# A change to a kernel

A Trainium2 kernel in raw Bass. Each change is traced through the code before it is run; then its result is given, and at the end why.

## The inputs

From the reference program:

~~~python
kernel_name = 'mk_flamingo_gated_d2_seqx_r4_ae9ca8'
~~~

The reference program's inputs, by name, type and shape:

~~~text
x: float32 [32, 100, 512]
ctx_2048: float32 [32, 361, 512]
mask_BxSx4224_bf0: bool [32, 100, 1056]
g_xattn: float32 [2]
g_ffn: float32 [2]
L0_xattn_decay: float32 []
L0_xattn_W_in: float32 [512, 512]
L0_xattn_b_in: float32 [512]
L0_xattn_W_out: float32 [512, 512]
L0_xattn_b_out: float32 [512]
L0_xattn_gamma: float32 [512]
L0_xattn_beta: float32 [512]
L0_ffn_gate_w: float32 [16, 512]
L0_ffn_w_gate: float32 [16, 512, 352]
L0_ffn_w_up: float32 [16, 512, 352]
L0_ffn_w_down: float32 [16, 352, 512]
L0_ffn_ws_gate: float32 [512, 704]
L0_ffn_ws_up: float32 [512, 704]
L0_ffn_ws_down: float32 [704, 512]
L1_xattn_wq: float32 [512, 512]
L1_xattn_wk: float32 [512, 512]
L1_xattn_wv: float32 [512, 512]
L1_xattn_wo: float32 [512, 512]
L1_ffn_gate_w: float32 [2048, 512]
L1_ffn_up_w: float32 [2048, 512]
L1_ffn_down_w: float32 [512, 2048]
~~~

## The kernel

This version passes the check below. Parts that the changes do not touch are left out, as marked.

~~~python
from contextlib import ExitStack
import concourse.bass as bass
from concourse import mybir
F32 = mybir.dt.float32
BF16 = mybir.dt.bfloat16
U32 = mybir.dt.uint32
I32 = mybir.dt.int32
ALU = mybir.AluOpType
ACT = mybir.ActivationFunctionType
AX = mybir.AxisListType
P = 128
B, S, D = 32, 100, 512
# ... lines 13 to 18 left out
E, I, CAP = 16, 352, 256
# ... lines 20 to 27 left out
HI, LO = 0, 1
PAIRS = [(HI, HI), (HI, LO), (LO, HI)]
class Steps:
    def __init__(self, eng, sem):
        self.eng, self.sem, self.n, self.base = eng, sem, 0, 0
# ... lines 33 to 119 left out
def summary_phase(nc, g, ctx, g_xattn, g_ffn, decay, W_in, b_in, W_out, b_out,
# ... lines 121 to 123 left out
    with ExitStack() as es:
        def sb(name, shape, dt=F32):
            return es.enter_context(nc.sbuf_tensor(name, shape, dt))
        def sem(name):
            return nc.alloc_semaphore(f"summary_{name}")
# ... lines 129 to 161 left out
        with nc.Block() as block:
# ... lines 163 to 211 left out
                def part(t, k):
                    pool.wait_ge(round_done, t + 1)
                    if later(t, 2):
                        pool.wait_ge(wT_ps, 2 * t - 2)
                    pool.tensor_tensor(blocks(dq[k][:, :, :].rearrange("p a n -> p (a n)")),
                                       blocks(wr[k][:, :, :].rearrange("p a n -> p (a n)")),
                                       wide(scale[k][:, :], MXB), ALU.mult).then_inc(dq_done, 1)
                repeat(pool, Steps(pool, None), 16, part, unroll=2)
            @block.scalar
            def _(act):
# ... lines 222 to 224 left out
                def keep_four(t):
                    act.wait_ge(four_ps, t)
                    act.activation(sumT[0][:, :, bass.ds(2 * t - 4, 4)],
                                   bank[3][:, 0:DC * 4].rearrange("p (c b) -> p c b", c=DC), ACT.Copy
                                   ).then_inc(four_kept, 2)
                def part(t, k):
                    if k == 0 and later(t, 2):
                        keep_four(t)
                    if k == 1:
                        act.wait_ge(row_mm, 2 * t + 2)
                        if later(t, 2):
                            act.wait_ge(four_ps, t - 1)
                        act.activation(four[:, :], bank[0][0:4, :], ACT.Copy).then_inc(four_out, 2)
                    for n in range(2):
                        act.wait_ge(wT_ps, 2 * t + n + 1)
                        act.activation((g["gateT"], g["upT"])[n][:, HI, :, bass.ds(t * P, P)],
                                       bank[1 + n][:, :].rearrange("p (c i) -> p c i", c=DC),
                                       ACT.Copy).then_inc(wT_hi, 1)
                    if isinstance(t, int) and t == 14:
                        for n in range(8):
                            act.wait_ge(sq_ps, n + 1)
                            act.activation(WT[n // 4][:, n % 4, :], bank[4 + n % 4][:, :], ACT.Copy
                                           ).then_inc(sq_ev, 1)
# ... lines 248 to 250 left out
                act.activation(sumT[1][:, :, :], bank[5][:, 0:DC * B].rearrange("p (c b) -> p c b", c=DC),
                               ACT.Copy).then_inc(fin_act, 1)
            @block.vector
            def _(dve):
# ... lines 255 to 275 left out
                def low(t):
                    for n in range(2):
                        dve.wait_ge(wT_hi, 2 * t + n + 1)
                        w = (g["gateT"], g["upT"])[n]
                        dve.tensor_tensor(w[:, LO, :, bass.ds(t * P, P)],
                                          bank[1 + n][:, :].rearrange("p (c i) -> p c i", c=DC),
                                          w[:, HI, :, bass.ds(t * P, P)], ALU.subtract).then_inc(wT_lo, 1)
                def part(t, k):
                    dve.wait_ge(wst_in[k], t * 16 + (32 if k == 0 else 16))
                    if later(t, 2):
                        dve.wait_ge(dq_done, t - 1)
                    flat, r, m = (v[:, :, :].rearrange("p a n -> p (a n)") for v in (wstage[k], wr[k], wm))
                    mx_scales(dve, st, flat, amax[:, :], scale[k][:, :], inv[:, :])
                    mx_round(dve, st, flat, inv[:, :], r, m)
                    dve.tensor_tensor(r, r, m, ALU.subtract).then_inc(round_done, 1)
                    if later(t, 1):
                        low(t - 1)
                    dve.wait_ge(round_done, t + 1)
# ... lines 294 to 323 left out
                def part(t, k):
                    if k == 0 and later(t, 2):
                        turn_four(t)
                    for i in range(2):
                        pe.wait_ge(row_a[2 * k + i], t * 16 + (32 if k == 0 else 16))
                        m = 2 * k + i
                        for r, (_, rows) in enumerate(CT):
                            ins = pe.matmul(bank[0][0:4, :], wcol[0:rows, r, m, :], crow[m][0:rows, r, :],
                                            start=m == 0 and r == 0, stop=m == 3 and r == 2)
                        ins.then_inc(row_mm, 1)
                    pe.wait_ge(dq_done, t + 1)
                    for n in range(2):
                        if later(t, 1):
                            pe.wait_ge(wT_lo, 2 * t - 1 + n)
                        for c in range(DC):
                            ins = pe.transpose(bank[1 + n][:, c * P:(c + 1) * P], dq[k][:, n, c * P:(c + 1) * P],
                                               ident[:, :])
                        ins.then_inc(wT_ps, 1)
                    if isinstance(t, int) and t == 14:
                        squares()
# ... lines 344 to 382 left out
def last_of(t, count):
    return isinstance(t, int) and t == count - 1
def route_phase(nc, g, x_f, gamma, beta, gate_w, ws_gate, ws_up, ws_down, x1_d, xs_d, pick_d, slots_d):
# ... lines 386 to 390 left out
    with ExitStack() as es:
        def sb(name, shape, dt=F32):
            return es.enter_context(nc.sbuf_tensor(name, shape, dt))
        def sem(name):
            return nc.alloc_semaphore(f"route_{name}")
# ... lines 396 to 400 left out
        before, ones = sb("before", [P, P], BF16), sb("ones", [P, P], BF16)
# ... lines 402 to 440 left out
        def routes(t):
            return not last_of(t, NG + 1)
# ... lines 443 to 446 left out
        def raw_parts(n):
            if n < 2:
                return [(raw[:, 0:DC * IS].rearrange("p (c i) -> p c i", c=DC),
                         [(gs, us)[n][:, h, :, :] for h in (HI, LO)])]
            tail = IS - 5 * P
            return [(raw[:, 0:5 * D].rearrange("p (c d) -> p c d", c=5), [ds_[:, h, 0:5, :] for h in (HI, LO)]),
                    (raw[0:tail, 5 * D:6 * D], [ds_[0:tail, h, 5, :] for h in (HI, LO)])]
        with nc.Block() as block:
            @block.sync
            def _(sp):
# ... lines 457 to 469 left out
                def part(t, _):
                    if shares(t):
                        if later(t, 2):
                            sp.wait_ge(xr_out, t * 16 - 16)
                        sp.dma_start(xr[:, :, :], x1of[:, bass.ds(t * GT - GT, GT), :]).then_inc(xr_in, 16)
                    if routes(t):
                        sp.wait_ge(x1_done, t + 1)
                        sp.dma_start(x1of[:, bass.ds(t * GT, GT), :], x[:, :, :]).then_inc(x1_out, 16)
                        sp.wait_ge(x1_out, t * 16 + 16)
                        if not last_of(t, NG):
                            sp.wait_ge(xn_done, t + 1)
                            sp.dma_start(x[:, :, :], rowsof[:, bass.ds(t * GT + GT, GT), :]).then_inc(x_in, 16)
                        sp.wait_ge(sidx_done, t + 1)
                        sp.dma_start(pickof[:, bass.ds(t * GT, GT), :], pick[:, :, :]).then_inc(pick_out, 16)
                    if shares(t):
                        sp.wait_ge(xr_done, t * GT)
                        sp.dma_start(xsof[:, bass.ds(t * GT - GT, GT), :], xr[:, :, :]).then_inc(xr_out, 16)
# ... lines 487 to 490 left out
            def _(pool):
# ... lines 492 to 516 left out
                def part(t, _):
# ... lines 518 to 529 left out
                    pool.tensor_tensor(rows[:, :, LO, :], y[:, :, :], rows[:, :, HI, :],
# ... lines 531 to 543 left out
            def _(act):
                act.wait_ge(gw_ps, 1)
                act.activation(gwT[:, HI, :, :], bank[7][:, 0:DC * E].rearrange("p (c e) -> p c e", c=DC),
                               ACT.Copy).then_inc(gw_hi, 1)
                for n in range(3):
                    act.wait_ge(raw_in, n * 32 + 32)
                    for src, (high, _) in raw_parts(n):
                        ins = act.activation(high, src, ACT.Copy)
# ... lines 552 to 559 left out
                def hidden_hi(t, q):
# ... lines 561 to 566 left out
                    act.activation(hT[0:n, HI, m, t0 * P:(t0 + tn) * P], hs[q % 2][0:n, 0:tn * P], ACT.Copy
                                   ).then_inc(hT_hi, 1)
                def part(t, _):
                    if shares(t):
                        silu(t, 0)
                        for q in range(NQ):
                            if q < NQ - 1:
                                silu(t, q + 1)
                            hidden_hi(t, q)
                    if routes(t):
                        for j in range(GT):
                            act.wait_ge(xT_ps, t * GT + j + 1)
                            act.activation(xT[:, j, HI, :, :].rearrange("p c q -> p (c q)"), bank[TURN[j]][:, :],
                                           ACT.Copy).then_inc(xT_hi, 1)
                        if later(t, 1):
                            act.wait_ge(scattered, t * (GT * 32))
                        act.activation(rows[:, :, HI, :], y[:, :, :], ACT.Copy).then_inc(rows_hi, 1)
                        act.wait_ge(nmax_done, t + 1)
                        for j in range(GT):
                            ins = act.activation(probs[:, j, :], bank[7][:, j * E:(j + 1) * E], ACT.Exp,
                                                 bias=nmax[:, j:j + 1], accum_out=esum[:, j:j + 1])
                        ins.then_inc(exp_done, 1)
                repeat(act, Steps(act, None), NG + 1, part, head=2, tail=1)
            @block.vector
            def _(dve):
                st = Steps(dve, dve_c)
                dve.wait_ge(gw_hi, 1)
                dve.tensor_tensor(gwT[:, LO, :, :], bank[7][:, 0:DC * E].rearrange("p (c e) -> p c e", c=DC),
                                  gwT[:, HI, :, :], ALU.subtract).then_inc(gw_lo, 1)
                def hidden_lo(t, q):
                    (t0, tn), m, (_, n) = chunk(q)
                    dve.wait_ge(hT_hi, t * NQ - NQ + q + 1)
                    dve.tensor_tensor(hT[0:n, LO, m, t0 * P:(t0 + tn) * P], hs[q % 2][0:n, 0:tn * P],
# ... lines 600 to 640 left out
                def part(t, _):
# ... lines 642 to 686 left out
                    for j in range(GT):
                        dve.wait_ge(xT_hi, t * GT + j + 1)
                        dve.tensor_tensor(xT[:, j, LO, :, :].rearrange("p c q -> p (c q)"), bank[TURN[j]][:, :],
# ... lines 690 to 822 left out
                            pe.wait_ge(xT_hi, t * GT + j + 1)
                            pe.wait_ge(xT_lo, t * GT + j + 1)
                            if j == 0:
                                if later(t, 1):
                                    pe.wait_ge(exp_done, t)
                                else:
                                    pe.wait_ge(gw_lo, 1)
                            n = 0
                            for c in range(DC):
                                for a, w in PAIRS:
                                    ins = pe.matmul(bank[7][:, j * E:(j + 1) * E], xT[:, j, a, c, :],
                                                    gwT[:, w, c, :], start=n == 0, stop=n == 11)
                                    n += 1
                        ins.then_inc(logit_ps, 1)
                    if shares(t):
                        for j in range(3):
                            down(t, j)
                    if routes(t):
                        pe.wait_ge(picks_done, t + 1)
                        at = slice(RANK, RANK + GT * E)
                        pe.matmul(bank[7][:, at], before[:, :], picks[:, :, :].rearrange("p j e -> p (j e)"),
                                  start=True, stop=False)
                        pe.matmul(bank[7][:, at], ones[:, :], counts[:, 0:GT, :].rearrange("p j e -> p (j e)"),
                                  start=False, stop=True).then_inc(rank_ps, 1)
                    if shares(t):
                        for j in range(3, GT):
                            down(t, j)
                repeat(pe, Steps(pe, None), NG + 1, part, head=2, tail=1)
def expert_phase(nc, g, w_gate, w_up, w_down, down2, squares, slots_d, eout_d):
    ident, identb, bank, downT = g["ident"], g["identb"], g["bank"], g["downT"]
    wT = g["wT"]
    with ExitStack() as es:
        def sb(name, shape, dt=F32):
            return es.enter_context(nc.sbuf_tensor(name, shape, dt))
        def sem(name):
            return nc.alloc_semaphore(f"expert_{name}")
        gu_raw = sb("gu_raw", [P, 2, DC, I])
        down_raw = sb("down_raw", [P, 3, D])
        gu = [sb(f"gu{k}", [P, 2, 2, DC, I], BF16) for k in range(2)]
        dn = sb("dn", [P, 2, 3, D], BF16)
        xs = sb("xs", [P, 2, 2, D], BF16)
        xsT = [sb(f"xsT{k}", [P, 2, DC, CAP], BF16) for k in range(2)]
        act_g = [sb(f"act_g{k}", [P, CAP]) for k in range(2)]
        h = [sb(f"h{k}", [P, CAP]) for k in range(2)]
        hT = sb("hT", [P, 2, 3, CAP], BF16)
        eo = [sb(f"eo{k}", [P, D]) for k in range(2)]
        wstage = sb("estage", [P, D])
        wr = sb("er", [P, D])
        wm, dq = sb("em", [P, D]), sb("edq", [P, D])
        wscale = sb("escale", [P, D // MXB])
        wamax, winv = sb("eamax", [P, D // MXB]), sb("einv", [P, D // MXB])
        wst_in = sem("wst_in")
        square = sb("esquare", [P, D])
        sq_in = sem("sq_in")
        sq_ps, sq_hi, sq_lo = sem("sq_ps"), sem("sq_hi"), sem("sq_lo")
        dve_c, round_done, dq_done, wT_ps, wT_hi, wT_lo = (sem(n) for n in (
            "dve_c", "round_done", "dq_done", "wT_ps", "wT_hi", "wT_lo"))
        downv = down2.rearrange("(p r) (a n) -> p (r a) n", r=4, n=D)
        gu_in, down_in = sem("gu_in"), sem("down_in")
        xs_in = sem("xs_in")
        gu_hi, gu_lo, dn_hi, dn_lo = sem("gu_hi"), sem("gu_lo"), sem("dn_hi"), sem("dn_lo")
        xs_ps, xsT_done, xsT_done_v = sem("xs_ps"), sem("xsT_done"), sem("xsT_done_v")
        gu_ps, silu_done, h_done, hT_hi, hT_lo = (sem(n) for n in (
            "gu_ps", "silu_done", "h_done", "hT_hi", "hT_lo"))
        out_ps, eo_done = sem("out_ps"), sem("eo_done")
        eo_out = [sem(f"eo_out{k}") for k in range(2)]
        with nc.Block() as block:
            @block.sync
            def _(sp):
                def load_xs(t):
                    sp.dma_start(xs[:, :, :, :].rearrange("p s h d -> p s (h d)"),
                                 slots_d[bass.ds(t * CAP, CAP), :].rearrange("(s p) d -> p s d", p=P)
                                 ).then_inc(xs_in, 16)
                def load_w(t):
                    for n, w in enumerate((w_gate, w_up)):
                        sp.dma_start(gu_raw[:, n, :, :],
                                     w[bass.ds(t, 1), :, :].rearrange("a (c p) i -> p (a c) i", p=P)
                                     ).then_inc(gu_in, 16)
                def load_down(t):
                    rows = w_down[bass.ds(t, 1), :, :].rearrange("a i d -> (a i) d")
                    sp.dma_start(down_raw[:, 0:2, :], rows[0:256, :].rearrange("(c p) d -> p c d", p=P)
                                 ).then_inc(down_in, 16)
                    sp.dma_start(down_raw[0:I - 256, 2, :], rows[256:I, :]).then_inc(down_in, 16)
                def load_mx(t):
                    sp.dma_start(wstage[:, :], downv[:, bass.ds(t, 1), :].rearrange("p a n -> p (a n)")
                                 ).then_inc(wst_in, 16)
                def load_squares(t):
                    for n, w in enumerate(squares):
                        sp.dma_start(square[n * 32:n * 32 + 32, :], w[bass.ds(t * 32, 32), :]
                                     ).then_inc(sq_in, 16)
                load_w(0)
                load_xs(0)
                load_down(0)
                load_mx(0)
                load_squares(0)
                sp.wait_ge(xs_ps, 2)
# ... lines 919 to 926 stand in the diff
                        load_down(t + 1)
                    if not isinstance(t, int) or t < E - 2:
                        sp.wait_ge(xs_ps, 2 * t + 4)
                        load_xs(t + 2)
                    if later(t, 1):
                        sp.wait_ge(sq_ps, t)
                        load_squares(t)
                    if not last_of(t, E):
                        sp.wait_ge(round_done, t + 1)
                        load_mx(t + 1)
                    for s in range(2):
                        sp.wait_ge(eo_done, 2 * t + s + 1)
                        sp.dma_start(eout_d[bass.ds(t * CAP + s * P, P), :], eo[s][:, :]).then_inc(eo_out[s], 16)
                repeat(sp, Steps(sp, None), E, part, unroll=2, tail=2)
                for s in range(2):
                    sp.wait_ge(eo_out[s], E * 16)
            @block.gpsimd
            def _(pool):
                def part(t, _):
                    pool.wait_ge(dn_hi, t + 1)
                    pool.tensor_tensor(dn[:, LO, 0:2, :], down_raw[:, 0:2, :], dn[:, HI, 0:2, :], ALU.subtract)
                    pool.tensor_tensor(dn[0:I - 256, LO, 2, :], down_raw[0:I - 256, 2, :],
                                       dn[0:I - 256, HI, 2, :], ALU.subtract).then_inc(dn_lo, 1)
                    pool.wait_ge(round_done, t + 1)
                    if later(t, 1):
                        pool.wait_ge(wT_ps, t)
                    pool.tensor_tensor(blocks(dq[:, :]), blocks(wr[:, :]), wide(wscale[:, :], MXB),
                                       ALU.mult).then_inc(dq_done, 1)
# ... lines 955 to 965 stand in the diff
                        act.wait_ge(out_ps, 2 * t)
                    act.activation(dn[:, HI, 0:2, :], down_raw[:, 0:2, :], ACT.Copy)
                    act.activation(dn[0:I - 256, HI, 2, :], down_raw[0:I - 256, 2, :], ACT.Copy
                                   ).then_inc(dn_hi, 1)
                def mx_hi(t):
                    act.wait_ge(wT_ps, t + 1)
                    act.activation(downT[:, HI, bass.ds(t, 1), :, :].rearrange("p a c i -> p (a c) i"),
                                   bank[6][:, :].rearrange("p (c i) -> p c i", c=DC), ACT.Copy).then_inc(wT_hi, 1)
                def squares_hi(t):
# ... lines 975 to 989 stand in the diff
                            act.wait_ge(h_done, 3 * t + m - 1)
                        act.activation(act_g[(k + m) % 2][0:rows, :], bank[(k + m) % 2][0:rows, 0:CAP], ACT.Silu
                                       ).then_inc(silu_done, 1)
                        act.wait_ge(h_done, 3 * t + m + 1)
# ... lines 994 to 1001 stand in the diff
                            act.wait_ge(eo_out[s], t * 16)
                        act.activation(eo[s][:, :], bank[4 + s][:, :], ACT.Copy).then_inc(eo_done, 1)
                        if s == 0 and later(t, 1):
                            mx_hi(t - 1)
                            squares_hi(t - 1)
                    if not last_of(t, E):
                        split_down(t + 1)
                repeat(act, Steps(act, None), E, part, unroll=2, tail=2)
                mx_hi(E - 1)
                squares_hi(E - 1)
            @block.vector
            def _(dve):
                st = Steps(dve, dve_c)
                def mx_low(t):
                    dve.wait_ge(wT_hi, t + 1)
                    lo, hi = (downT[:, h, bass.ds(t, 1), :, :].rearrange("p a c i -> p (a c) i") for h in (LO, HI))
                    dve.tensor_tensor(lo, bank[6][:, :].rearrange("p (c i) -> p c i", c=DC), hi,
                                      ALU.subtract).then_inc(wT_lo, 1)
                def squares_low(t):
                    dve.wait_ge(sq_hi, t + 1)
                    lo, hi = (wT[:, h, :, :, bass.ds(t * 32, 32)].rearrange("p c n i -> p (c n) i")
                              for h in (LO, HI))
                    dve.tensor_tensor(lo, bank[7][:, :].rearrange("p (a i) -> p a i", i=32), hi,
                                      ALU.subtract).then_inc(sq_lo, 1)
                def mx_piece(t, k, n):
                    if n == 0:
                        dve.wait_ge(wst_in, t * 16 + 16)
                        if later(t, 1):
                            dve.wait_ge(dq_done, t)
                        mx_scales(dve, st, wstage[:, :], wamax[:, :], wscale[:, :], winv[:, :])
                    if n == 1:
# ... lines 1033 to 1052 stand in the diff
                            dve.wait_ge(hT_hi, 3 * t + m - 1)
                            dve.wait_ge(hT_lo, 3 * t + m - 1)
                        dve.tensor_tensor(h[(k + m) % 2][0:rows, :], act_g[(k + m) % 2][0:rows, :],
                                          bank[(k + m) % 2][0:rows, CAP:2 * CAP], ALU.mult).then_inc(h_done, 1)
                        mx_piece(t, k, m)
                        dve.wait_ge(hT_hi, 3 * t + m + 1)
                        if later(t, 1):
                            dve.wait_ge(out_ps, 2 * t)
# ... lines 1061 to 1067 stand in the diff
                    dve.wait_ge(round_done, t + 1)
                repeat(dve, st, E, part, unroll=2, tail=2)
                mx_low(E - 1)
                squares_low(E - 1)
            @block.tensor
            def _(pe):
                def turn(t, k):
                    pe.wait_ge(xs_in, t * 16 + 16)
                    for s in range(2):
                        if later(t, 1):
                            pe.wait_ge((xsT_done, xsT_done_v)[s], t)
                        for q in range(2 * DC):
                            ins = pe.transpose(bank[2 + s][:, q * 64:(q + 1) * 64].bitcast(BF16),
                                               xs[:, s, q // DC, (q % DC) * P:(q % DC + 1) * P], identb[:, :])
                        ins.then_inc(xs_ps, 1)
                def mx_turn(t):
                    pe.wait_ge(dq_done, t + 1)
                    if later(t, 1):
                        pe.wait_ge(wT_lo, t)
                    for c in range(DC):
                        ins = pe.transpose(bank[6][:, c * P:(c + 1) * P], dq[:, c * P:(c + 1) * P], ident[:, :])
                    ins.then_inc(wT_ps, 1)
                def turn_squares(t, k):
                    pe.wait_ge(sq_in, t * 64 + 64)
                    if later(t, 1):
                        pe.wait_ge(sq_lo, t)
                    for c in range(DC):
                        ins = pe.transpose(bank[7][:, c * P:(c + 1) * P], square[:, c * P:(c + 1) * P],
                                           ident[:, :])
                    ins.then_inc(sq_ps, 1)
                turn(0, 0)
# ... lines 1099 to 1106 stand in the diff
                        for u in range(2):
                            n = 0
                            for c in range(DC):
                                for a, w in PAIRS:
                                    ins = pe.matmul(bank[(k + m) % 2][0:rows, u * CAP:(u + 1) * CAP],
                                                    gu[k][:, w, u, c, i0:i0 + rows], xsT[k][:, a, c, :],
                                                    start=n == 0, stop=n == 11)
                                    n += 1
                        ins.then_inc(gu_ps, 1)
                    if not last_of(t, E):
                        turn(t + 1, 1 - k)
                    if later(t, 1):
                        mx_turn(t - 1)
                        turn_squares(t - 1, 1 - k)
                    pe.wait_ge(hT_hi, 3 * t + 3)
                    pe.wait_ge(hT_lo, 3 * t + 3)
                    pe.wait_ge(dn_lo, t + 1)
                    for s in range(2):
                        if later(t, 1):
                            pe.wait_ge(eo_done, 2 * t + s - 1)
                        n = 0
                        for c, (_, rows) in enumerate(IC):
                            for a, w in PAIRS:
                                ins = pe.matmul(bank[4 + s][:, :], hT[0:rows, a, c, s * P:(s + 1) * P],
                                                dn[0:rows, w, c, :], start=n == 0, stop=n == 8)
                                n += 1
                        ins.then_inc(out_ps, 1)
                repeat(pe, Steps(pe, None), E, part, unroll=2, tail=2)
                mx_turn(E - 1)
                turn_squares(E - 1, 1)
def attention_phase(nc, g, ctx, xs_d, pick_d, eout_d, x2_d, x3_d):
    ident, gains, bank, wT = g["ident"], g["gains"], g["bank"], g["wT"]
    WQ, WK, WV, WO = range(4)
    NB = 4
    GR = B // NB
    SCALE = float(D) ** -0.5
    KEYS = CTX + S
    VC = CT + [(CTX, S)]
    with ExitStack() as es:
        def sb(name, shape, dt=F32):
            return es.enter_context(nc.sbuf_tensor(name, shape, dt))
        def sem(name):
            return nc.alloc_semaphore(f"attention_{name}")
        crow = [sb(f"arow{k}", [P, 3, D]) for k in range(2)]
        V = sb("V", [P, 2, 3, D], BF16)
        Vn = [sb(f"Vn{k}", [S, 2, D], BF16) for k in range(2)]
        KT = sb("KT", [P, 2, DC, CTX], BF16)
        xin = [sb(f"xin{k}", [S, D]) for k in range(NB)]
        pick = [sb(f"apick{k}", [S, 4], U32) for k in range(NB)]
        fetched = sb("fetched", [S, 2, D])
        xres = [sb(f"xres{k}", [S, D]) for k in range(2)]
        xn = sb("axn", [S, NB, D])
        xgT = sb("xgT", [P, 2, DC, NB * S], BF16)
        qT, nkT = sb("qT", [P, 2, DC, NB * S], BF16), sb("nkT", [P, 2, DC, NB * S], BF16)
        prob = sb("prob", [S, KEYS + LAST - S])
# ... lines 1162 to 1190 left out
        with nc.Block() as block:
            @block.sync
            def _(sp):
# ... lines 1194 to 1199 left out
                def send_x2(t, i):
# ... lines 1201 to 1204 left out
                    if not last_of(t, GR):
# ... lines 1206 to 1213 left out
                def part(t, _):
                    for i in range(NB):
                        b, k = t * NB + i, i % 2
                        if normed_at(t, i):
                            send_x2(*normed_at(t, i))
                        sp.wait_ge(x3_done, b + 1)
                        sp.dma_start(x3_d[bass.ds(b * S, S), :], xres[k][:, :]).then_inc(x3_out[k], 16)
                        if not (last_of(t, GR) and i >= 2):
                            sp.wait_ge(x3_out[k], dma_count(b, k))
                            load_xres(b + 2, k)
# ... lines 1224 to 1227 left out
            def _(pool):
# ... lines 1229 to 1236 left out
                def values(b, k):
                    pool.wait_ge(v_hi, b + 1)
                    pool.tensor_tensor(V[:, LO, 0:2, :], crow[k][:, 0:2, :], V[:, HI, 0:2, :], ALU.subtract)
                    pool.tensor_tensor(V[0:LAST, LO, 2, :], crow[k][0:LAST, 2, :], V[0:LAST, HI, 2, :],
# ... lines 1241 to 1259 left out
                def part(t, _):
                    for i in range(NB):
                        if normed_at(t, i):
                            norm(t * NB + i + NB + 1)
                            if normed_at(t, i, 1):
                                fetch(*normed_at(t, i, 1))
                        if not (last_of(t, GR) and i == NB - 1):
                            values(t * NB + i + 1, (i + 1) % 2)
                repeat(pool, st, GR, part, tail=2)
            @block.scalar
            def _(act):
# ... lines 1271 to 1275 left out
                def keys_hi(b, chunks):
                    for c in chunks:
# ... lines 1278 to 1280 left out
                        act.activation(KT[:, HI, c, :], bank[1 + c % 2][:, 0:CTX], ACT.Copy).then_inc(kT_hi, 1)
                def rows_hi(t):
                    for i in range(NB):
                        act.wait_ge(x_ps, t * NB + i + 1)
                        act.activation(xgT[:, HI, :, i * S:(i + 1) * S],
                                       bank[1 + i % 2][:, 0:DC * S].rearrange("p (c s) -> p c s", c=DC),
                                       ACT.Copy).then_inc(xg_hi, 1)
                def project_hi(t):
                    for q in range(8):
                        act.wait_ge(qk_ps, t * 8 + q + 1)
                        act.activation((qT, nkT)[q // DC][:, HI, q % DC, :], bank[(3, 5)[q % 2]][:, 0:NB * S],
                                       ACT.Copy).then_inc(qk_hi, 1)
                def new_values_hi(b, k):
                    act.wait_ge(vn_ps, b + 1)
                    act.activation(Vn[k][:, HI, :], bank[3][0:S, :], ACT.Copy).then_inc(vn_hi, 1)
                def values_hi(b, k):
# ... lines 1297 to 1299 left out
                    act.activation(V[:, HI, 0:2, :], crow[k][:, 0:2, :], ACT.Copy)
                    act.activation(V[0:LAST, HI, 2, :], crow[k][0:LAST, 2, :], ACT.Copy).then_inc(v_hi, 1)
                def attended_hi(b):
# ... lines 1303 to 1305 left out
                    act.activation(oT[:, HI, :, :].rearrange("p c s -> p (c s)"), bank[6][:, 0:DC * S],
                                   ACT.Copy).then_inc(oT_hi, 1)
# ... lines 1308 to 1315 left out
                def part(t, _):
                    for i in range(NB):
# ... lines 1318 to 1323 left out
                        if i == NB - 1 and not last_of(t, GR):
# ... lines 1325 to 1327 left out
                        if not (last_of(t, GR) and i == NB - 1):
# ... lines 1329 to 1331 left out
                        if i == NB - 1 and not last_of(t, GR):
# ... lines 1333 to 1336 left out
                        act.activation(pT[:, HI, 0:2, :].rearrange("p c s -> p (c s)"), bank[4][:, 0:2 * S], ACT.Copy)
                        act.activation(pT[0:LAST, HI, 2:4, :].rearrange("p c s -> p (c s)"),
                                       bank[4][0:LAST, 2 * S:4 * S], ACT.Copy).then_inc(pT_hi, 1)
                        if not (last_of(t, GR) and i >= 2):
# ... lines 1341 to 1345 left out
                        act.activation(o[:, :], bank[5][0:S, :], ACT.Copy, scale=rinv[:, k:k + 1]).then_inc(o_done, 1)
                        if not (last_of(t, GR) and i == NB - 1):
# ... lines 1348 to 1351 left out
            def _(dve):
# ... lines 1353 to 1374 left out
                def keys_lo(b, chunks):
                    for c in chunks:
                        dve.wait_ge(kT_hi, b * DC + c + 1)
                        dve.tensor_tensor(KT[:, LO, c, :], bank[1 + c % 2][:, 0:CTX], KT[:, HI, c, :],
                                          ALU.subtract).then_inc(kT_lo, 1)
                def rows_lo(t):
                    for i in range(NB):
                        dve.wait_ge(xg_hi, t * NB + i + 1)
                        dve.tensor_tensor(xgT[:, LO, :, i * S:(i + 1) * S],
                                          bank[1 + i % 2][:, 0:DC * S].rearrange("p (c s) -> p c s", c=DC),
                                          xgT[:, HI, :, i * S:(i + 1) * S], ALU.subtract).then_inc(xg_lo, 1)
                def project_lo(t):
                    for q in range(8):
                        dve.wait_ge(qk_hi, t * 8 + q + 1)
                        w = (qT, nkT)[q // DC]
                        dve.tensor_tensor(w[:, LO, q % DC, :], bank[(3, 5)[q % 2]][:, 0:NB * S],
                                          w[:, HI, q % DC, :], ALU.subtract).then_inc(qk_lo, 1)
                def new_values_lo(b, k):
                    dve.wait_ge(vn_hi, b + 1)
                    dve.tensor_tensor(Vn[k][:, LO, :], bank[3][0:S, :], Vn[k][:, HI, :],
                                      ALU.subtract).then_inc(vn_lo, 1)
                def attended_lo(b):
                    dve.wait_ge(oT_hi, b + 1)
                    dve.tensor_tensor(oT[:, LO, :, :].rearrange("p c s -> p (c s)"), bank[6][:, 0:DC * S],
# ... lines 1399 to 1411 left out
                def part(t, _):
                    for i in range(NB):
# ... lines 1414 to 1422 left out
                        if i == NB - 1 and not last_of(t, GR):
# ... lines 1424 to 1426 left out
                        if not (last_of(t, GR) and i == NB - 1):
# ... lines 1428 to 1430 left out
                        if i == NB - 1 and not last_of(t, GR):
# ... lines 1432 to 1437 left out
                        dve.tensor_tensor(pT[:, LO, 0:2, :].rearrange("p c s -> p (c s)"), bank[4][:, 0:2 * S],
                                          pT[:, HI, 0:2, :].rearrange("p c s -> p (c s)"), ALU.subtract)
                        dve.tensor_tensor(pT[0:LAST, LO, 2:4, :].rearrange("p c s -> p (c s)"),
# ... lines 1441 to 1451 left out
            def _(pe):
# ... lines 1453 to 1519 left out
                def part(t, _):
                    for i in range(NB):
# ... lines 1522 to 1538 left out
                        if i == NB - 1 and not last_of(t, GR):
# ... lines 1540 to 1543 left out
                        if not (last_of(t, GR) and i == NB - 1):
# ... lines 1545 to 1548 left out
                        if i == NB - 1 and not last_of(t, GR):
# ... lines 1550 to 1563 left out
                        if i == NB - 1 and not last_of(t, GR):
# ... lines 1565 to 1583 left out
def mx_phase(nc, g, x3_d, out_f):
# ... lines 1585 to 1587 left out
    with ExitStack() as es:
        def sb(name, shape, dt=F32):
            return es.enter_context(nc.sbuf_tensor(name, shape, dt))
        def sem(name):
            return nc.alloc_semaphore(f"mx_{name}")
# ... lines 1593 to 1614 left out
        with nc.Block() as block:
# ... lines 1616 to 1622 left out
                def part(t, k):
                    if not isinstance(t, int) or t < NT - 2:
                        sp.wait_ge(xn_done, t + 1)
                        load(xin, t + 2, k, xin_in)
                    sp.wait_ge(y_done, t + 1)
                    sp.dma_start(out_f[bass.ds(t * P, P), :], xres[k][:, :]).then_inc(out_sent[k], 16)
                    if not isinstance(t, int) or t < NT - 2:
                        sp.wait_ge(out_sent[k], dma_count(t, k))
                        load(xres, t + 2, k, xres_in)
# ... lines 1632 to 1635 left out
            def _(pool):
# ... lines 1637 to 1649 left out
                def part(t, _):
                    if not last_of(t, NT):
                        rows(t + 1)
                    for j in range(2):
                        q = 2 * t + j
                        pool.wait_ge(hround_done, q + 1)
                        if later(t, 1) or j:
                            pool.wait_ge(hT_ps, 2 * q)
                        pool.tensor_tensor(blocks(hq[:, :]), blocks(hr[:, :]), wide(hscale[:, :], MXB),
                                           ALU.mult).then_inc(hdq_done, 1)
                repeat(pool, st, NT, part, tail=1)
            @block.scalar
            def _(act):
                def rows_hi(t, k):
                    act.wait_ge(x_ps, t + 1)
                    act.activation(xqT[k][:, HI, :, :].rearrange("p c s -> p (c s)"), bank[7][:, :],
                                   ACT.Copy).then_inc(xq_hi, 1)
                def hidden_hi(q):
                    for v in range(2):
                        act.wait_ge(hT_ps, 2 * q + v + 1)
                        act.activation(hT[:, HI, 4 * v:4 * v + 4, :].rearrange("p c s -> p (c s)"),
                                       bank[4 + v][:, :], ACT.Copy).then_inc(hT_hi, 1)
                rows_hi(0, 0)
                def part(t, k):
                    for j in range(2):
                        q = 2 * t + j
                        for v in range(2):
                            act.wait_ge(gu_ps, 2 * q + v + 1)
                            act.activation(act_g[v][:, :], bank[v][:, :], ACT.Silu).then_inc(silu_done, 1)
                            if v == 0 and j == 1 and not last_of(t, NT):
                                rows_hi(t + 1, 1 - k)
                        if later(t, 1) or j:
                            hidden_hi(q - 1)
# ... lines 1683 to 1685 left out
            def _(dve):
# ... lines 1687 to 1701 left out
                def rows_lo(t, k):
                    dve.wait_ge(xq_hi, t + 1)
                    dve.tensor_tensor(xqT[k][:, LO, :, :].rearrange("p c s -> p (c s)"), bank[7][:, :],
                                      xqT[k][:, HI, :, :].rearrange("p c s -> p (c s)"),
                                      ALU.subtract).then_inc(xq_lo, 1)
                def hidden_lo(q):
                    for v in range(2):
                        dve.wait_ge(hT_hi, 2 * q + v + 1)
                        dve.tensor_tensor(hT[:, LO, 4 * v:4 * v + 4, :].rearrange("p c s -> p (c s)"),
# ... lines 1711 to 1722 left out
                def part(t, k):
                    for j in range(2):
                        q = 2 * t + j
                        for v in range(2):
                            dve.wait_ge(silu_done, 2 * q + v + 1)
                            dve.tensor_tensor(hraw[:, v * D:(v + 1) * D], act_g[v][:, :], bank[2 + v][:, :],
                                              ALU.mult).then_inc(h_done, 1)
                            if v == 0 and j == 0 and not last_of(t, NT):
                                rows(t + 1, 1 - k)
                            if v == 0 and j == 1:
                                if not last_of(t, NT):
                                    rows_lo(t + 1, 1 - k)
                                if later(t, 1):
                                    add(t - 1, 1 - k)
                        if later(t, 1) or j:
                            hidden_lo(q - 1)
                            dve.wait_ge(hdq_done, q)
                        dve.wait_ge(h_done, 2 * q + 2)
                        mx_scales(dve, st, hraw[:, :], hamax[:, :], hscale[:, :], hinv[:, :])
                        mx_round(dve, st, hraw[:, :], hinv[:, :], hr[:, :], hm[:, :])
                        dve.tensor_tensor(hr[:, :], hr[:, :], hm[:, :], ALU.subtract).then_inc(hround_done, 1)
# ... lines 1744 to 1747 left out
            def _(pe):
# ... lines 1749 to 1792 left out
                def part(t, k):
                    pe.wait_ge(xq_hi, t + 1)
                    pe.wait_ge(xq_lo, t + 1)
                    for j in range(2):
                        gate_up(t, k, j, 0)
                        if later(t, 1):
                            down(t - 1, j)
                        if j == 1 and not last_of(t, NT):
                            turn_rows(t + 1)
                        gate_up(t, k, j, 1)
                        if later(t, 1) or j:
                            turn_hidden(2 * t + j - 1)
# ... lines 1805 to 1829 left out
~~~

## The check

Each version is built for the chip and then run in the instruction-level simulator with its race detector on. The run must end, and the outputs must be finite and agree with the reference within bounds. A version can fail by a data race, a semaphore race, a deadlock, NaN or inf, wrong values, a read of memory that it has not written, or a refusal by the build. The simulator fills memory that was never written with NaN and refuses most reads of bytes that still belong to an earlier tile.

## Change 1, to the kernel above

~~~diff
--- before.py
+++ after.py
@@ -919,8 +919,8 @@
                 load_xs(1)
                 def part(t, k):
                     if not last_of(t, E):
-                        sp.wait_ge(gu_hi, t + 1)
-                        sp.wait_ge(gu_lo, t + 1)
+                        sp.wait_ge(gu_hi, 2 * t + 2)
+                        sp.wait_ge(gu_lo, 2 * t + 2)
                         load_w(t + 1)
                         sp.wait_ge(dn_hi, t + 1)
                         sp.wait_ge(dn_lo, t + 1)
@@ -955,11 +955,11 @@
                 repeat(pool, Steps(pool, None), E, part)
             @block.scalar
             def _(act):
-                def split(t, k):
-                    act.wait_ge(gu_in, t * 32 + 32)
+                def split(t, k, n):
+                    act.wait_ge(gu_in, t * 32 + 16 * n + 16)
                     if later(t, 2):
                         act.wait_ge(gu_ps, 3 * t - 3)
-                    act.activation(gu[k][:, HI, :, :, :], gu_raw[:, :, :, :], ACT.Copy).then_inc(gu_hi, 1)
+                    act.activation(gu[k][:, HI, n, :, :], gu_raw[:, n, :, :], ACT.Copy).then_inc(gu_hi, 1)
                 def split_down(t):
                     act.wait_ge(down_in, t * 32 + 32)
                     if later(t, 1):
@@ -975,15 +975,18 @@
                     act.wait_ge(sq_ps, t + 1)
                     act.activation(wT[:, HI, :, :, bass.ds(t * 32, 32)].rearrange("p c n i -> p (c n) i"),
                                    bank[7][:, :].rearrange("p (a i) -> p a i", i=32), ACT.Copy).then_inc(sq_hi, 1)
-                split(0, 0)
-                split_down(0)
-                def part(t, k):
+                def slots_of(t, k):
                     act.wait_ge(xs_ps, 2 * t + 1)
                     if later(t, 2):
                         act.wait_ge(gu_ps, 3 * t - 3)
                     act.activation(xsT[k][:, :, :, 0:P].rearrange("p h c q -> p (h c) q"),
                                    bank[2][:, :].bitcast(BF16).rearrange("p (c q) -> p c q", q=P),
                                    ACT.Copy).then_inc(xsT_done, 1)
+                for n in range(2):
+                    split(0, 0, n)
+                slots_of(0, 0)
+                split_down(0)
+                def part(t, k):
                     for m, (_, rows) in enumerate(IC):
                         act.wait_ge(gu_ps, 3 * t + m + 1)
                         if later(t, 1) or m >= 2:
@@ -994,8 +997,11 @@
                         if later(t, 1):
                             act.wait_ge(out_ps, 2 * t)
                         act.activation(hT[0:rows, HI, m, :], h[(k + m) % 2][0:rows, :], ACT.Copy).then_inc(hT_hi, 1)
+                        if m == 1 and not last_of(t, E):
+                            split(t + 1, 1 - k, 0)
                     if not last_of(t, E):
-                        split(t + 1, 1 - k)
+                        slots_of(t + 1, 1 - k)
+                        split(t + 1, 1 - k, 1)
                     for s in range(2):
                         act.wait_ge(out_ps, 2 * t + s + 1)
                         if later(t, 1):
@@ -1033,20 +1039,23 @@
                         mx_round(dve, st, wstage[:, :], winv[:, :], wr[:, :], wm[:, :])
                     if n == 2:
                         dve.tensor_tensor(wr[:, :], wr[:, :], wm[:, :], ALU.subtract).then_inc(round_done, 1)
-                def split(t, k):
-                    dve.wait_ge(gu_hi, t + 1)
-                    dve.tensor_tensor(gu[k][:, LO, :, :, :].rearrange("p n c i -> p (n c i)"),
-                                      gu_raw[:, :, :, :].rearrange("p n c i -> p (n c i)"),
-                                      gu[k][:, HI, :, :, :].rearrange("p n c i -> p (n c i)"),
+                def split(t, k, n):
+                    dve.wait_ge(gu_hi, 2 * t + n + 1)
+                    dve.tensor_tensor(gu[k][:, LO, n, :, :].rearrange("p c i -> p (c i)"),
+                                      gu_raw[:, n, :, :].rearrange("p c i -> p (c i)"),
+                                      gu[k][:, HI, n, :, :].rearrange("p c i -> p (c i)"),
                                       ALU.subtract).then_inc(gu_lo, 1)
-                split(0, 0)
-                def part(t, k):
+                def slots_of(t, k):
                     dve.wait_ge(xs_ps, 2 * t + 2)
                     if later(t, 2):
                         dve.wait_ge(gu_ps, 3 * t - 3)
                     dve.tensor_copy(xsT[k][:, :, :, P:CAP].rearrange("p h c q -> p (h c) q"),
                                     bank[3][:, :].bitcast(BF16).rearrange("p (c q) -> p c q", q=P)
                                     ).then_inc(xsT_done_v, 1)
+                for n in range(2):
+                    split(0, 0, n)
+                slots_of(0, 0)
+                def part(t, k):
                     for m, (_, rows) in enumerate(IC):
                         dve.wait_ge(silu_done, 3 * t + m + 1)
                         if later(t, 1) or m >= 2:
@@ -1061,7 +1070,9 @@
                         dve.tensor_tensor(hT[0:rows, LO, m, :], h[(k + m) % 2][0:rows, :], hT[0:rows, HI, m, :],
                                           ALU.subtract).then_inc(hT_lo, 1)
                     if not last_of(t, E):
-                        split(t + 1, 1 - k)
+                        slots_of(t + 1, 1 - k)
+                        for n in range(2):
+                            split(t + 1, 1 - k, n)
                     if later(t, 1):
                         mx_low(t - 1)
                         squares_low(t - 1)
@@ -1099,8 +1110,8 @@
                 def part(t, k):
                     pe.wait_ge(xsT_done, t + 1)
                     pe.wait_ge(xsT_done_v, t + 1)
-                    pe.wait_ge(gu_hi, t + 1)
-                    pe.wait_ge(gu_lo, t + 1)
+                    pe.wait_ge(gu_hi, 2 * t + 2)
+                    pe.wait_ge(gu_lo, 2 * t + 2)
                     for m, (i0, rows) in enumerate(IC):
                         if later(t, 1) or m >= 2:
                             pe.wait_ge(h_done, 3 * t + m - 1)
~~~

### Trace

1. Hunks in order.
   - SP: the waits before `load_w(t + 1)` go from `gu_hi`/`gu_lo` `t + 1` to `2 * t + 2`.
   - ACT `split(t, k, n)`: waits `gu_in` at `t * 32 + 16 * n + 16`; one half of `gu_raw` into one half of `gu[k]` HI.
   - ACT `slots_of`: the `xsT` copy from bank 2 becomes a function, called before the loop and after the m loop of each trip but the last.
   - ACT part: `split(t + 1, 1 - k, 0)` after m == 1; `slots_of` and half 1 after the m loop.
   - DVE `split` in halves, with `gu_hi` at `2 * t + n + 1`; `slots_of` for bank 3 moved likewise.
   - DVE part end: `slots_of(t + 1)`, then both halves.
   - PE: `gu_hi`/`gu_lo` waits at `2 * t + 2`.

2. Counts of `gu_hi` and `gu_lo`. Each trip's weights now produce two increments on each. After expert 0: 2 and 2; SP and PE at t = 0 wait for 2. At t = 7, experts 0..7 give 16 and the waits ask 16. At t = 15 PE asks 32, and 16 experts give 32. SP skips its wait at t = 15. DVE at t = 7 asks for 15, then 16, matching half order on ACT (0 then 1). The counts agree.

3. Does half 0 of expert t + 1 overwrite `gu[1 - k]` while PE still reads expert t - 1? ACT runs `split(t + 1, 1 - k, 0)` in trip t and waits `gu_ps >= 3 * (t + 1) - 3 = 3t`, the last matmul group of expert t - 1. At t = 1 this is `gu_ps >= 3`: expert 0's three groups. At t = 0, `later(1, 2)` covers no wait and `gu[1]` is fresh. DVE's LO write follows `gu_hi`, which ACT raised after that wait. Closed.

4. Can ACT's early split close a cycle? It needs `load_w(t + 1)`, which SP issues at the top of trip t after `gu_hi`, `gu_lo >= 2t + 2`. ACT supplies expert t's last `gu_hi` in trip t - 1, DVE the `gu_lo` at the end of trip t - 1. SP reaches trip t after `eo_done >= 2t`, given by ACT at the end of trip t - 1. Nothing there needs ACT past m == 1 of trip t. Closed.

5. Does `slots_of(t + 1)` after the m loop of trip t hang? It wants `xs_ps >= 2t + 3` on ACT and `2t + 4` on DVE. PE issues `turn(t + 1, 1 - k)` in trip t after its gate/up groups. That turn needs `xsT_done`, `xsT_done_v >= t + 1`, both raised before the loop for t = 0 and in trip t - 1 otherwise. It also needs `xs_in >= (t + 1) * 16 + 16`: `load_xs(1)` precedes the SP loop, and `load_xs(t + 2)` waits for `xs_ps >= 2t + 4`. PE's third gate/up group needs `h_done >= 3t + 1`, which DVE gives inside the m loop. No cycle. `xsT[1 - k]` is guarded by `gu_ps >= 3t`, past expert t - 1's reads. Banks 2 and 3 are rewritten by turn(t + 2) only after `xsT_done` and `xsT_done_v` reach t + 2.

6. Operands and space. `gu[k][:, HI, n, :, :]` and `gu_raw[:, n, :, :]` are both `[P, DC, I]`; the DVE form flattens adjacent c and i of both. All are SBUF, and the only PSUM reads are the old ones. No buffer is added.

7. Is reloading `gu_raw` safe with halves? `load_w(t + 1)` rewrites both halves after `gu_hi`, `gu_lo >= 2t + 2`, that is, after all four readers of expert t. Closed.

8. What exactly does `gu_in` now promise? `load_w(t)` runs
   `for n, w in enumerate((w_gate, w_up))`, with `sp.dma_start(gu_raw[:, n, :, :], ...).then_inc(gu_in, 16)`.
   Nothing waits between the two transfers, so both are in flight with one semaphore. The former wait, `t * 32 + 32`, needed every increment of both. The new one for n = 0 is `t * 32 + 16`.
   At t = 0: total available is 32, the wait asks 16. Gate alone gives 16, up alone gives 16, or parts of both can. For example, gate at 10 plus up at 6 meets 16 while part of gate is unlanded.
   At t = 7: the base is 224; the wait asks 240 and the two transfers lead to 256. At t = 15: base 480, wait 496, end 512. The ambiguity is present every trip.

9. Could the shared SP queue order the two completions? The Trainium skill's DMA page says it does not: completion is not FIFO per issuing engine, each participating engine counts separately, and two DMAs in flight on one semaphore let an early increment of the later one fill the count of the earlier. It asks for one semaphore per slot in flight. The 16 intermediate value therefore does not identify the gate half. The wait for n = 1, at `t * 32 + 32`, is exact.

10. Does some other wait order the gate transfer before ACT's read? Before the first `split(0, 0, 0)` ACT has only this wait in the phase. In trip t, after m == 1, `gu_ps >= 3t` and the `h_done` waits concern expert t or earlier and do not include `load_w(t + 1)`. So nothing orders it.
   Are other shared DMA semaphores here read mid-pair? `down_in` is waited at `t * 32 + 32` and `sq_in` at `t * 64 + 64`, whole batches. `xs_in` has one load per count: `load_xs(1)` follows `xs_ps >= 2`, which implies load 0 landed. Only the new `gu_in` wait stops inside a batch.

11. Weighing. Counts, buffer reuse and progress close. The remaining fault is the `gu_in` wait at `t * 32 + 16`, which the increments of either `w_gate` or `w_up` can meet, from the first split on. The consequence would be a read of `gu_raw[:, 0]` against a transfer still writing, a data race; but the ambiguous wait itself comes first and exists on every schedule. The forecast is a semaphore race, with a data race on `gu_raw` as the nearest alternative.

Verdict before the run: it fails with a semaphore race (chance of passing: 6 in 100).

### Result

The version failed with a semaphore race.

~~~text
SemaphoreRace: Activation (I-4096) waits for semaphore $111 expert_gu_in >= 16, which can be met by SP (I-3849) (incremented it to 16) and also by SP (I-3850) (incremented it to 32): on hardware the wait may pass after either.
~~~

## Trying a fix

Steps 8 and 9 found it. Activation I-4096 is `split(0, 0, 0)`, waiting `expert_gu_in >= 16`; SP I-3849 and I-3850 are the unordered `w_gate` and `w_up` transfers of `load_w(0)`. Each half needs its own semaphore, counted 16 per expert, which also keeps the early half split.

~~~diff
--- before.py
+++ after.py
@@ -879,5 +879,5 @@
             "dve_c", "round_done", "dq_done", "wT_ps", "wT_hi", "wT_lo"))
         downv = down2.rearrange("(p r) (a n) -> p (r a) n", r=4, n=D)
-        gu_in, down_in = sem("gu_in"), sem("down_in")
+        gu_in, down_in = [sem(f"gu_in{n}") for n in range(2)], sem("down_in")
         xs_in = sem("xs_in")
         gu_hi, gu_lo, dn_hi, dn_lo = sem("gu_hi"), sem("gu_lo"), sem("dn_hi"), sem("dn_lo")
@@ -898,5 +898,5 @@
                         sp.dma_start(gu_raw[:, n, :, :],
                                      w[bass.ds(t, 1), :, :].rearrange("a (c p) i -> p (a c) i", p=P)
-                                     ).then_inc(gu_in, 16)
+                                     ).then_inc(gu_in[n], 16)
                 def load_down(t):
                     rows = w_down[bass.ds(t, 1), :, :].rearrange("a i d -> (a i) d")
@@ -957,5 +957,5 @@
             def _(act):
                 def split(t, k, n):
-                    act.wait_ge(gu_in, t * 32 + 16 * n + 16)
+                    act.wait_ge(gu_in[n], t * 16 + 16)
                     if later(t, 2):
                         act.wait_ge(gu_ps, 3 * t - 3)
~~~

Each `gu_in[n]` has one transfer per expert, and `load_w(t + 1)` follows `gu_hi >= 2 * t + 2`, hence both ACT waits of expert t. At t = 7 each wait asks 128, exactly eight loads; at t = 15 it asks 256. One more semaphore is allocated, likely within those available, though other phases' declarations are partly left out. A later fault in the moved `slots_of` calls could have been hidden, but their counts and order close. Chance of passing: 90 in 100.

The patched version passed the check.

The run confirms the build, the ordering and the outputs of the patched version, which was not run on a chip. The patch cures the fault: each wait now needs every increment of the one transfer it reads. It costs one more semaphore and gives up no part of the change; half 0 can still start before half 1 lands. The forecast's room for one more semaphore rested partly on left-out declarations; the build accepted the extra one. No other printed wait needs the same mend.

## Why change 1 failed

The deciding rule is in the message and in the Trainium skill's DMA page: a DMA's increments come from engines that finish independently, so two DMAs in flight must not share a semaphore that is waited on midway. Before the change, the wait for `t * 32 + 32` needed every increment of both transfers and was exact.

The fault could also show on a chip: ACT could copy bytes of the gate half of `gu_raw` before the transfer has landed them. The page reports stale partitions from such sharing in one trn2 test program; this kernel was not run on a chip.

The trace in hindsight. The forecast was right, by the real cause. Step 8 decided it, by placing the wait of 16 inside a batch of 32. Step 9 ruled out queue order, and step 10 found no other wait that orders the gate transfer before ACT's read. Recounted, these hold: `gu_in` waits of 240 at t = 7 and 496 at t = 15, inside batches ending at 256 and 512; `gu_hi` waits of 15 and 16 for expert 7.

The result settles the ambiguous wait. The data race on `gu_raw` that step 11 named as nearest was not reported; the patched version does not have it, since each half waits on its own semaphore. That version also keeps the halved counts and the moved `slots_of` calls, and it passed the check, which bears out the closing of steps 2 to 7 for the version as a whole.

To carry over. When one wait covering a batch of DMAs is split so that a consumer starts after part of the batch, check whether the DMAs share a semaphore while in flight. A value short of the batch total does not say which transfer landed.
